# A change to a kernel

A Trainium2 kernel in raw Bass. Each change is traced through the code before it is run; then its result is given, and at the end why.

## The inputs

The reference program's inputs, by name, type and shape:

~~~text
L0_attn_a_hidden_states: float32 [2, 1024, 128]
L0_attn_a_norm_w: float32 [128]
L0_attn_a_W_in: float32 [128, 512]
L0_attn_a_conv_w: float32 [256, 1, 4]
L0_attn_a_W_x: float32 [256, 96]
L0_attn_a_W_dt: float32 [64, 256]
L0_attn_a_b_dt: float32 [256]
L0_attn_a_A_log: float32 [256, 16]
L0_attn_a_D_param: float32 [256]
L0_attn_a_W_out: float32 [256, 128]
L0_attn_b_W_query: float32 [128, 128]
L0_attn_b_W_key: float32 [128, 128]
L0_attn_b_W_value: float32 [128, 128]
L0_ffn_W1: float32 [128, 512]
L0_ffn_b1: float32 [512]
L0_ffn_quantum_phases: float32 [512]
L0_ffn_quantum_weights_real: float32 [512]
L0_ffn_quantum_weights_imag: float32 [512]
L0_ffn_W2: float32 [512, 128]
L0_ffn_b2: float32 [128]
~~~

## The kernel

This version passes the check below. Parts that the changes do not touch are left out, as marked.

~~~python
from contextlib import ExitStack
import numpy as np
import concourse.bass as bass
from concourse import mybir
ALU = mybir.AluOpType
ACT = mybir.ActivationFunctionType
AX_X = mybir.AxisListType.X
F32 = mybir.dt.float32
BF16 = mybir.dt.bfloat16
P = 128
BATCH, SEQ, D = 2, 1024, 128
TILES = SEQ // P
E, NST, RANK, KCONV = 256, 16, 64, 4
EH = E // P
F = 512
FC = F // P
CH = 512
NCH = SEQ // CH
TPC = CH // P
B3 = 96
SLOTS = 4
STEPS = NST * EH
NPT = 4
QK = float(1.0 / np.sqrt(D))
LN_EPS, RMS_EPS = 1e-5, 1e-6
ROUND = 1.5 * 2.0 ** 23
TWO_PI = 2.0 * np.pi
# ... lines 28 to 31 left out
PI_LO = float(np.nextafter(np.float32(np.pi), np.float32(0)))
ATANH = (2.0000000076817575, 0.6666632164139702, 0.4002459522991947, 0.27965157756134756, 0.28157778314218707)
I32 = mybir.dt.int32
ROOT_GUESS = 0x5f3759df
DA, BB, YY, SIDE = 0, 2, 3, 5
UP, SUM = 1, (0, 3)
TAIL = 13
def outs(name, k):
    return [(name + "_out", k, h) for h in range(EH)]
def convolved(k, h):
    return [("x", k, h, 0), ("x", k, h, 1)]
NORM_FIRST = [("norm", 0, p) for p in range(5)]
TURN_FIRST = [("turn", 0), ("turn", 1), ("turned", 0), ("turned", 1), ("norm", 0, 5)]
ALONE = (
# ... lines 46 to 52 left out
BESIDE = [
# ... lines 54 to 86 left out
HALVES = [("norm2", 0, 0), ("norm2", 0, 1), ("norm3", 0, 0), ("norm3", 0, 1), ("norm4", 0, 0), ("norm2", 1, 0),
          ("norm4", 0, 1), ("norm2", 1, 1), ("norm3", 1, 0), ("norm3", 1, 1), ("norm4", 1, 0), ("norm4", 1, 1)]
GROUPS = [h for h in HALVES if h[0] != "norm3"]
HT = TILES // 2
NORM_PARTS = 15
for _p in range(NORM_PARTS):
    BESIDE[25 + _p // 4].append(("half_norm", 0, _p))
def side_use(step):
    name, k = step[:2]
    if name == "half_turn":
        return [("half", k, 1)]
    if name in ("turn", "xdb", "b3"):
        return [(name, k, 1)]
    if name in ("z", "dt") or name == "x" and step[3] == 0:
        return [(f"{name}{step[2]}", k, 1)]
    return []
SIDE_USES = (
    sum((side_use(s) for s in TURN_FIRST + ALONE), [])
    + sum((side_use(s) for n in range(NST + 6) for s in BESIDE[n]), []) + [("out", 0, 1)]
    + sum((side_use(s) for n in range(NST + 6, 2 * NST) for s in BESIDE[n]), []) + [("out", 1, 1)]
    + [("half", 1, 1), ("half", 2, 1), ("qkv", (0, 0), 3), ("half", 3, 1), ("qkv", (0, 1), 3), ("out", 2, 1),
       ("half", 4, 1), ("half", 5, 1), ("out", 3, 1), ("half", 6, 1), ("half", 7, 1),
       ("half", 8, 1), ("qkv", (1, 0), 3), ("half", 9, 1), ("qkv", (1, 1), 3), ("half", 10, 1), ("half", 11, 1)]
)
FIRST, DONE = {}, {}
BANK, BEFORE = [], []
for _s, _b, _n in SIDE_USES:
    FIRST[_s, _b] = len(BANK)
    for _i in range(_n):
        _bank = SIDE + 2 if (_s, _b) == ("out", 2) else SIDE + (BANK[-1] - SIDE + 1) % 3 if BANK else SIDE
        BEFORE.append(len(BANK) - BANK[::-1].index(_bank) if _bank in BANK else 0)
        BANK.append(_bank)
    DONE[_s, _b] = len(BANK)
def build(nc, hidden, norm_w, w_in, conv_w, w_x, w_dt, b_dt, a_log, d_param, w_out,
          w_q, w_k, w_v, w1, b1, phases, q_real, q_imag, w2, b2, out):
    with ExitStack() as ctx:
        def sb(name, shape, dt=F32):
            return ctx.enter_context(nc.sbuf_tensor(name, shape, dt))
        def sem(name):
            return ctx.enter_context(nc.semaphore(name))
# ... lines 127 to 187 left out
        def as_slots(t):
            return t.rearrange("p h (s t) -> p (h s) t", t=CH)
# ... lines 190 to 195 left out
        def qT(b):
            return du[:, b, 0, :]
        def kT(b):
            return du[:, b, 1, :]
        c_dram = nc.dram_tensor("c_scratch", [BATCH, NST, SEQ], F32, kind="Internal").ap()
        ps = ctx.enter_context(nc.psum_tensor("ps", [P, 8, CH], F32))
# ... lines 202 to 216 left out
        side_filled = sem("side_filled")
        side_copied = sem("side_copied")
        xn_ready = sem("xn_ready")
        x1_ready = sem("x1_ready")
# ... lines 221 to 269 left out
            def __init__(self, eng, s):
                self.eng, self.s, self.n = eng, s, 0
            def add(self, ins):
                ins.then_inc(self.s, 1)
                self.n += 1
            def wait(self):
                self.eng.wait_ge(self.s, self.n)
            def link(self, ins):
                self.add(ins)
                self.wait()
        def is0(v):
            return isinstance(v, int) and v == 0
        x_dram = hidden.rearrange("b (t p) d -> b p t d", p=P)
        out_dram = out.rearrange("b (t p) d -> b p t d", p=P)
        def x_of(b):
            return x_tok[:, b * TILES:(b + 1) * TILES, :]
        def half_of(b, h):
            return x_of(b)[:, h * HT:(h + 1) * HT, :]
        def flat(ap):
            return ap.rearrange("p a t -> p (a t)")
        def cols(k):
            return slice(k % NCH * CH, (k % NCH + 1) * CH)
        def b3_full(k):
            return du[0:B3, k // NCH, 0, cols(k)]
        def xT_of(b):
            return xnT[:, b, KCONV - 1:]
# ... lines 296 to 299 left out
        N_SMALL, N_MAMBA, N_LATE = 5, 5, 9
        block = ctx.enter_context(nc.Block())
        @block.sync
        def _(sp):
# ... lines 304 to 307 left out
            sp.dma_start(wdt_sb[:, :], w_dt).then_inc(mamba_w_loaded, 16)
            sp.dma_start(wout_sb[:, :, :], w_out.rearrange("(p c) d -> p c d", c=EH)).then_inc(mamba_w_loaded, 16)
            sp.dma_start(convw_sb[:, :], conv_w.rearrange("e o k -> (e o k)").partition_broadcast(P)).then_inc(small_w_loaded, 16)
            sp.dma_start(a_sb[:, :, :], a_log.rearrange("(p c) n -> p c n", c=EH)).then_inc(small_w_loaded, 16)
            sp.dma_start(bdt_sb[:, :], b_dt.rearrange("(p c) -> p c", c=EH)).then_inc(small_w_loaded, 16)
            sp.dma_start(dpar_sb[:, :], d_param.rearrange("(p c) -> p c", c=EH)).then_inc(small_w_loaded, 16)
            sp.dma_start(theta[:, :], phases.rearrange("(p c) -> p c", c=FC)).then_inc(small_w_loaded, 16)
            sp.dma_start(x_of(1), x_dram[1]).then_inc(x_loaded[1], 16)
            for dst, src in ((b1_sb, b1), (wr_sb, q_real), (wi_sb, q_imag)):
                sp.dma_start(dst[:, :], src.rearrange("(p c) -> p c", c=FC)).then_inc(late_w_loaded, 16)
            sp.dma_start(b2_sb[:, :], b2.partition_broadcast(P)).then_inc(late_w_loaded, 16)
            sp.dma_start(w1_sb[:, :], w1).then_inc(late_w_loaded, 16)
            sp.dma_start(w2_sb[:, :, :], w2.rearrange("(p c) d -> p c d", c=FC)).then_inc(late_w_loaded, 16)
            for dst, src in ((wq_sb, w_q), (wk_sb, w_k), (wv_sb, w_v)):
                sp.dma_start(dst[:, :], src).then_inc(late_w_loaded, 16)
            for q in range(BATCH * NCH):
                b, c = q // NCH, q % NCH
                sp.wait_ge(side_copied, DONE["xdb", q])
                sp.dma_start(c_dram[b, :, c * CH:(c + 1) * CH], xdb[RANK + NST:RANK + 2 * NST, cols(q)]).then_inc(c_stored, 16)
                sp.wait_ge(c_stored, 16 * (q + 1))
                for g in range(NST // 2):
                    if q:
                        sp.wait_ge(prod_ready, STEPS * (q - 1) + 4 * (g + 1))
                    src = c_dram[b, 2 * g:2 * g + 2, c * CH:(c + 1) * CH].partition_broadcast(P)
                    sp.dma_start(c_all[:, 2 * g:2 * g + 2, :], src).then_inc(c_loaded, 16)
                    sp.wait_ge(c_loaded, 16 * (q * NST // 2 + g + 1))
            finals = [g for g in GROUPS if g[0] == "norm4"]
            for i, (_, b, h) in enumerate(finals):
                sp.wait_ge(x_final, i + 1)
                sp.dma_start(out_dram[b][:, h * HT:(h + 1) * HT, :], half_of(b, h)).then_inc(stored, 16)
            sp.wait_ge(stored, 16 * len(finals))
        @block.gpsimd
        def _(pool):
            chain = Chain(pool, pool_chain)
            g = nc.gpsimd
            g.memset(two[:, :], 2.0).then_inc(consts_made, 1)
            chain.link(g.memset(ident[:, :], 0.0))
            g.affine_select(out=ident[:, :], in_=ident[:, :], compare_op=ALU.not_equal, fill=1.0, base=0,
                            pattern=[[-1, P]], channel_multiplier=1).then_inc(consts_made, 1)
            chain.link(g.memset(wb3_sb[:, :, :], 0.0))
            pool.wait_ge(mamba_w_loaded, 16 * N_MAMBA)
            for part in range(3):
                ins = g.tensor_copy(wb3_sb[:, :, 32 * part:32 * part + NST], wx_sb[:, :, RANK:RANK + NST])
            ins.then_inc(wb3_ready, 1)
            chain.link(g.memset(bsel[:, :, :], 0.0))
            for part in range(3):
                ins = g.affine_select(out=bsel[:, :, :], in_=bsel[:, :, :], compare_op=ALU.not_equal, fill=1.0,
                                      base=-32 * part, pattern=[[-1, NST], [0, P]], channel_multiplier=1)
                if part < 2:
                    chain.link(ins)
            ins.then_inc(consts_made, 1)
            def products(q, i, r):
                k = i * (2 * NPT) + (q * STEPS + 2 * r)
                c_row = flat(c_all[:, bass.ds(i * NPT + r, 1), :])
                for h in range(EH):
                    if h == 0 and r % 2 == 0:
                        pool.wait_ge(c_loaded, i * 32 + (16 * (q * NST // 2 + r // 2 + 1)))
                    pool.wait_ge(h_ready, k + (h + 1))
                    if not (q == 0 and is0(i) and r < 2):
                        pool.wait_ge(y_added, k + (h + 1 - SLOTS))
                    if not isinstance(i, int):
                        pool.nop(nofuse=True)
                    sl = (2 * r + h) % SLOTS
                    g.tensor_tensor(prod[:, sl, :], hs[:, sl, :], c_row, ALU.mult).then_inc(prod_ready, 1)
            def key_tile(J, col, first):
                if not first:
                    pool.wait_ge(scores_ready, J)
                if not isinstance(J, int):
                    pool.nop(nofuse=True)
                g.tensor_copy(kstat[:, :], kT(0)[:, bass.ds(col, P)]).then_inc(kstat_ready, 1)
            def ffn(groups):
                for g_ in groups:
                    i = HALVES.index(GROUPS[g_])
                    xh = half_of(*GROUPS[g_][1:])
                    pool.wait_ge(xn_ready, 2 * BATCH + i + 1)
                    g.tensor_tensor(xh, xh, b2_sb[:, :].unsqueeze(1).to_broadcast([P, HT, D]), ALU.add).then_inc(x_added, 1)
                    for f in range(FC):
                        U = FC * g_ + f
                        sl = U % SLOTS
                        pool.wait_ge(whole_ready, U + 1)
                        g.tensor_tensor(jbuf[:, sl, :], turn[:, sl, :], jbuf[:, sl, :], ALU.subtract).then_inc(part_ready, 1)
            def step(name, k, *args):
                if name == "tail" and k >= NCH and args[0] == 12:
                    b = k // NCH
                    pool.wait_ge(delta_ready, k - NCH + 1)
                    g.tensor_tensor(du[:, b, :, cols(k)], delta[:, b, :, cols(k)], u[:, b, :, cols(k)], ALU.mult).then_inc(du_ready, 1)
            def beside(n):
                for st in BESIDE[n]:
                    step(*st)
            def add_ln(b):
                pool.wait_ge(x1_ready, b + 1)
                pool.wait_ge(xn_ready, 2 * b + 2)
                g.tensor_tensor(x_of(b), x_of(b), x1, ALU.add).then_inc(x_added, 1)
            add_ln(0)
            add_ln(1)
            for q in range(NCH):
                for n in range(NST):
                    products(q, n // NPT, n % NPT)
                    beside(NST * q + n)
            ffn((0, 1))
            pool.wait_ge(side_copied, DONE["qkv", (0, 1)])
            key_tile(0, 0, True)
            for q in range(NCH, 2 * NCH):
                def tile(i, first):
                    J = i + (q - NCH) * NPT
                    for r in range(NPT):
                        products(q, i, r)
                        if r == 1 and not (q == 2 * NCH - 1 and first == "last"):
                            key_tile(J + 1, i * P + ((q - NCH) * NPT * P + P), False)
                tile(0, "first")
                with pool.Fori(1, NST // NPT - 1) as i:
                    tile(i, "")
                tile(NST // NPT - 1, "last")
            ffn((2, 3, 4, 5))
            ffn((6, 7))
        @block.scalar
        def _(act):
            chain = Chain(act, act_chain)
            s = nc.scalar
            def exp_tables():
                s.preload_act_table_set("natural_log_exp_and_others")
            def silu_sin_tables():
                s.preload_act_table_set("silu_and_others")
            def copy_out(use, dsts, rows=P, bias=None, func=None):
                for t, dst in enumerate(dsts):
                    w = FIRST[use] + t
                    act.wait_ge(side_filled, w + 1)
                    src = ps[0:rows, BANK[w], :]
                    if func is not None:
                        s.activation(dst, src, func).then_inc(side_copied, 1)
                    elif bias is None:
                        s.copy(dst, src).then_inc(side_copied, 1)
                    else:
                        s.activation(dst, src, ACT.Identity, bias=bias).then_inc(side_copied, 1)
            def halves(ap):
                return [ap[:, t * CH:(t + 1) * CH] for t in range(2)]
            def half_turned(i):
                _, b, h = HALVES[i]
                copy_out(("half", i), [xT_of(b)[:, cols(h)]])
            def step(name, k, *args):
                b = k // NCH
                if name == "turned":
                    copy_out(("turn", k), [xT_of(b)[:, cols(k)]])
                elif name == "half_turned":
                    half_turned(k)
                elif name in ("x_out", "z_out"):
                    h = args[0]
                    copy_out((f"{name[0]}{h}", k), [(u if name == "x_out" else zs)[:, b, h, cols(k)]], func=ACT.Silu if k < NCH else None)
                elif name == "silu_tables":
                    silu_sin_tables()
                elif name == "exp_tables":
                    exp_tables()
                elif name == "silu":
                    act.wait_ge(side_copied, DONE["x1", k + 1])
                    silu_sin_tables()
                    s.activation(u[:, b, :, :], u[:, b, :, :], ACT.Silu).then_inc(u_ready, 1)
                    exp_tables()
                elif name == "xdb_out":
                    if k >= NCH:
                        act.wait_ge(c_stored, 16 * (k - NCH + 1))
                    copy_out(("xdb", k), [xdb[:, cols(k)]], rows=RANK + 2 * NST)
                elif name == "dt_out":
                    h = args[0]
                    if k >= NCH:
                        act.wait_ge(du_ready, k - NCH + 1)
                    copy_out((f"dt{h}", k), [ebuf[:, h, cols(k)]], bias=bdt_sb[:, h:h + 1])
                elif name == "b3_out":
                    copy_out(("b3", k), [b3_full(k)], rows=B3)
                elif name == "b3_high":
                    act.wait_ge(side_copied, DONE["b3", k])
                    s.copy(b3[:, b, cols(k)], b3_full(k)).then_inc(b3_high, 1)
                elif name == "b3_mid":
                    act.wait_ge(b3_rest_ready, k + 1)
                    s.copy(b3[32:64, b, cols(k)], b3_rest[32:64, :]).then_inc(b3_mid_ready, 1)
                    s.copy(b3_mid[64:96, :], b3_rest[64:96, :]).then_inc(b3_mid_ready, 1)
                elif name == "tail":
                    softplus(k, *args)
            def softplus(k, p):
                b, lo, hi = k // NCH, cols(k).start, cols(k).stop
                if p == 0:
                    act.wait_ge(side_copied, DONE["dt1", k])
                    chain.add(s.activation(sbuf_[:, :, lo:hi], ebuf[:, :, lo:hi], ACT.Abs))
                elif p == 1:
                    chain.wait()
                    act.wait_ge(relu_part, k + 1)
                    chain.add(s.activation(ebuf[:, :, lo:hi], sbuf_[:, :, lo:hi], ACT.Exp, scale=-1.0))
                elif p == 2:
                    chain.wait()
                    chain.add(s.activation(sbuf_[:, :, lo:hi], ebuf[:, :, lo:hi], ACT.Ln, bias=two[:, :]))
                elif p == 3:
                    chain.wait()
                    s.activation(sbuf_[:, :, lo:hi], sbuf_[:, :, lo:hi], ACT.Exp, scale=-1.0).then_inc(e_ready, 1)
                elif p == 5:
                    act.wait_ge(s_ready, k + 1)
                    s.activation(s2buf[:, :, lo:hi], sbuf_[:, :, lo:hi], ACT.Square).then_inc(s2_ready, 1)
            def beside(n):
                for st in BESIDE[n]:
                    step(*st)
            def decays(q, i, r):
                b, c = q // NCH, q % NCH
                k = i * (2 * NPT) + (q * STEPS + 2 * r)
                for h in range(EH):
                    if not (q == 0 and is0(i) and r == 0):
                        act.wait_ge(h_ready, k + (h - 1))
                    s.activation(ps[:, DA + h, :], delta[:, b, h, c * CH:(c + 1) * CH], ACT.Exp,
                                 scale=a_sb[:, h, bass.ds(i * NPT + r, 1)]).then_inc(dA_ready, 1)
                    if c == 0 and not (is0(i) and r == 0):
                        sl = (2 * r + h - 2) % SLOTS
                        s.copy(state[:, bass.ds(i * (2 * NPT) + (2 * r + h - 2), 1)], hs[:, sl, CH - 1:CH])
            def last_states(q):
                for j in range(STEPS - 2, STEPS):
                    act.wait_ge(h_ready, q * STEPS + j + 1)
                    chain.add(s.copy(state[:, j:j + 1], hs[:, j % SLOTS, CH - 1:CH]))
            def mamba_out(q):
                copy_out(("out", q), [y2[:, 0, :]])
            def ffn(groups, aside):
                units = [FC * g_ + f for g_ in groups for f in range(FC)]
                if groups[0] == 0:
                    s.activation(zs[:, 1, :, :], zs[:, 1, :, :], ACT.Silu).then_inc(z_ready, 1)
                def evict(U):
                    act.wait_ge(hid_in_psum, U + 1)
                    if U >= SLOTS:
                        act.wait_ge(q_ready, U - SLOTS + 1)
                    s.activation(hid[:, U % SLOTS, :], ps[:, UP + U % 2, :], ACT.Identity,
                                 bias=b1_sb[:, U % FC:U % FC + 1]).then_inc(hid_ready, 1)
                def turns(U):
                    act.wait_ge(arg_ready, U + 1)
                    s.activation(turn[:, U % SLOTS, :], tbuf[:, U % SLOTS, :], ACT.Identity, bias=rho_turns[:, U % FC:U % FC + 1],
                                 scale=INV_2PI).then_inc(turns_ready, 1)
                def sine(U):
                    act.wait_ge(part_ready, U + 1)
                    s.activation(sn[:, U % SLOTS, :], jbuf[:, U % SLOTS, :], ACT.Sin, scale=2 * PI_LO).then_inc(sin_ready, 1)
                def relu(U):
                    act.wait_ge(q_ready, U + 1)
                    s.activation(act_sb[:, U % SLOTS, :], act_sb[:, U % SLOTS, :], ACT.Relu).then_inc(act_ready, 1)
                for n in range(len(units) + 3):
                    aside(n)
                    if n < len(units):
                        evict(units[n])
                    if n >= 1 and n - 1 < len(units):
                        turns(units[n - 1])
                    if n >= 2 and n - 2 < len(units):
                        sine(units[n - 2])
                    if n >= 3:
                        relu(units[n - 3])
            def qkv_copies(b, h):
                copy_out(("qkv", (b, h)), [qT(b)[:, cols(h)], kT(b)[:, cols(h)], flat(vt[:, h * HT:(h + 1) * HT, :])])
            def probabilities(J, par, bank, reuse):
                act.wait_ge(negm_ready, J + 1)
                if reuse:
                    act.wait_ge(pT_in_psum, (J - reuse) * 2 + 2)
                    act.wait_ge(rinv_ready, J - reuse + 1)
                s.activation(pm[:, par, :], flat(ps[:, bank:bank + 2, :]), ACT.Exp, bias=negm[:, par:par + 1],
                             scale=QK, accum_out=rsum[:, par:par + 1]).then_inc(probs_ready, 1)
            def pT_copy(J, par, low, high, reuse):
                act.wait_ge(pT_in_psum, J * 2 + 1)
                if reuse:
                    act.wait_ge(attn_out, J - reuse + 1)
                s.copy(flat(pT[:, par, 0:4, :]), ps[:, low, :]).then_inc(pT_low, 1)
                if high is not None:
                    act.wait_ge(pT_in_psum, J * 2 + 2)
                    s.copy(flat(pT[:, par, 4:8, :]), ps[:, high, :]).then_inc(pT_high, 1)
            exp_tables()
            act.wait_ge(consts_made, 1)
            act.wait_ge(small_w_loaded, 16 * N_SMALL)
            s.activation(a_sb[:, :, :], a_sb[:, :, :], ACT.Exp).then_inc(a_exp, 1)
            silu_sin_tables()
            for st in TURN_FIRST:
                step(*st)
            act.wait_ge(trig_args, 1)
            s.activation(trig[:, 4:6, :], trig[:, 0:2, :], ACT.Sin).then_inc(trig_done, 1)
            for st in ALONE:
                step(*st)
            act.wait_ge(a_ready, 1)
            for q in range(NCH):
                act.wait_ge(du_ready, q + 1)
                for n in range(NST):
                    decays(q, n // NPT, n % NPT)
                    if q and n == 0:
                        last_states(q - 1)
                    beside(NST * q + n)
                    if q and n == 6:
                        mamba_out(q - 1)
            def aside(n):
                if n == 3:
                    mamba_out(1)
                elif n == 4:
                    half_turned(1)
            silu_sin_tables()
            ffn((0, 1), aside)
            exp_tables()
            half_turned(2)
            act.wait_ge(out_read, 1)
            act.wait_ge(du_ready, NCH + 1)
            decays(NCH, 0, 0)
            qkv_copies(0, 0)
            decays(NCH, 0, 1)
            half_turned(3)
            for q in range(NCH, 2 * NCH):
                act.wait_ge(du_ready, q + 1)
                def tile(i, first, first_tile, out_copy=False):
                    J = i + (q - NCH) * NPT
                    for r in range(NPT):
                        if not (first and r < 2):
                            decays(q, i, r)
                        if r == (3 if first else 2):
                            probabilities(J, 0, SIDE, 0 if first else 1)
                        if out_copy and r == 1:
                            mamba_out(q - 1)
                        if first and r == 0:
                            qkv_copies(0, 1)
                        if q > NCH and first_tile and r == 0:
                            last_states(q - 1)
                        if r == 3:
                            pT_copy(J, 0, SIDE, SIDE + 1, 0 if first else 1)
                tile(0, q == NCH, True)
                tile(1, False, False, q > NCH)
                with act.Fori(2, NST // NPT) as i:
                    tile(i, False, False)
            silu_sin_tables()
            half_turned(4)
            def aside(n):
                if n == 2:
                    half_turned(5)
                elif n == 4:
                    mamba_out(2 * NCH - 1)
                elif n == 7:
                    half_turned(6)
                elif n == 11:
                    half_turned(7)
                elif n == 18:
                    half_turned(8)
            ffn((2, 3, 4, 5), aside)
            exp_tables()
            qkv_copies(1, 0)
            half_turned(9)
            qkv_copies(1, 1)
            for par in range(2):
                probabilities(TILES + par, par, 2 * par, 2)
            with act.Fori(0, TILES // 2 - 1) as i:
                for par in range(2):
                    J = i * 2 + (TILES + par)
                    pT_copy(J, par, 4, None, 2)
                    probabilities(J + 2, par, 2 * par, 2)
            pT_copy(2 * TILES - 2, 0, 4, None, 2)
            silu_sin_tables()
            pT_copy(2 * TILES - 1, 1, 4, None, 2)
            half_turned(10)
            def aside(n):
                if n == 3:
                    half_turned(11)
            ffn((6, 7), aside)
        @block.vector
        def _(dve):
            chain = Chain(dve, dve_chain)
            v_ = nc.vector
            def root_part(k, dst, lo, hi):
                v, y, t = var_eps[:, lo:hi], rstd0[:, lo:hi], newton[:, lo:hi]
                chain.wait()
                if k == 0:
                    ins = v_.tensor_scalar(y.bitcast(I32), v.bitcast(I32), 1, None, ALU.arith_shift_right)
                elif k == 1:
                    ins = v_.tensor_scalar(y.bitcast(I32), y.bitcast(I32), -1, ROOT_GUESS, ALU.mult, ALU.add)
                elif k % 3 == 2:
                    ins = v_.scalar_tensor_tensor(t, y, -0.5, y, ALU.mult, ALU.mult)
                elif k % 3 == 0:
                    ins = v_.tensor_tensor(t, t, v, ALU.mult)
                else:
                    ins = v_.scalar_tensor_tensor(y if k < 10 else dst[:, lo:hi], t, 1.5, y, ALU.add, ALU.mult)
                chain.add(ins)
            def inverse_root(dst, lo, hi):
                for k in range(11):
                    root_part(k, dst, lo, hi)
                chain.wait()
            def moments_part(k, b, lo, hi):
                xb = x_of(b)
                if k < 2:
                    for t in range(lo, hi):
                        if k == 0:
                            chain.add(v_.bn_stats(stats[:, t, :], xb[:, t, :]))
                        else:
                            if t == lo:
                                chain.wait()
                            chain.add(v_.bn_aggr(mv[:, t, :], stats[:, t, :]))
                else:
                    chain.wait()
                    chain.add(v_.tensor_scalar(var_eps[:, lo:hi], mv[:, lo:hi, 1], LN_EPS, None, ALU.add))
            def moments(b, lo, hi):
                for k in range(3):
                    moments_part(k, b, lo, hi)
            def normalise(b, dst, scale, lo, hi, signal, every):
                for t in range(lo, hi):
                    ins = v_.tensor_scalar(dst[:, t, :], x_of(b)[:, t, :], mv[:, t, 0:1], scale[:, t:t + 1],
                                           ALU.subtract, ALU.mult)
                    if t % every == every - 1:
                        ins.then_inc(signal, 1)
            def half_norm(i, parts=range(NORM_PARTS)):
                _, b, h = HALVES[i]
                lo, hi = h * HT, (h + 1) * HT
                for k in parts:
                    if k < 3:
                        moments_part(k, b, lo, hi)
                    elif k < NORM_PARTS - 1:
                        root_part(k - 3, rstd, lo, hi)
                    else:
                        last = max([-1] + [j for j in range(i) if HALVES[j][2] == h])
                        dve.wait_ge(side_filled, DONE["half", last] if last >= 0 else DONE["turn", NCH + h])
                        chain.wait()
                        normalise(b, xn, rstd, lo, hi, xn_ready, HT)
            def norm_step(b, p):
# ... lines 718 to 725 left out
                elif p == 5:
                    dve.wait_ge(*((x_added, 1) if b else (wconv_ready, 1)))
                    normalise(b, x1, rstd, 0, TILES, x1_ready, TILES)
                elif p == 4:
# ... lines 730 to 748 left out
            def softplus(k, p):
                b, lo, hi = k // NCH, cols(k).start, cols(k).stop
                def cut(t):
                    return t[:, :, lo:hi]
                e, v1, v2 = cut(ebuf), cut(sbuf_), cut(s2buf)
                dl = delta[:, b, :, lo:hi]
                if p == 0:
                    dve.wait_ge(side_copied, DONE["dt1", k])
                    v_.tensor_scalar(dl, e, 0.0, None, ALU.max).then_inc(relu_part, 1)
                elif p == 4:
# ... lines 759 to 766 left out
                elif p in (8, 9, 10):
                    chain.wait()
                    for h in range(EH):
                        chain.add(v_.scalar_tensor_tensor(e[:, h, :], e[:, h, :], ATANH[10 - p], (v1 if p == 10 else v2)[:, h, :], ALU.add, ALU.mult))
                elif p == 11:
                    chain.wait()
                    ins = v_.tensor_tensor(dl, dl, e, ALU.add)
                    if k >= NCH:
                        ins.then_inc(delta_ready, 1)
                    else:
                        chain.add(ins)
                elif p == 12 and k < NCH:
                    chain.wait()
                    v_.tensor_tensor(du[:, b, :, lo:hi], dl, u[:, b, :, lo:hi], ALU.mult).then_inc(du_ready, 1)
            def beside(n):
                for st in BESIDE[n]:
                    step(*st)
            def drive(q, i, r):
                b, c = q // NCH, q % NCH
                for h in range(EH):
                    if h == 0:
                        dve.wait_ge(B_ready, i * NPT + (q * NST + r + 1))
                    if not (q == 0 and is0(i) and r < 2):
                        dve.wait_ge(h_ready, i * (2 * NPT) + (q * STEPS + 2 * r + h + 1 - SLOTS))
                    v_.tensor_tensor(dbu[:, (2 * r + h) % SLOTS, :], ps[:, BB, :], du[:, b, h, c * CH:(c + 1) * CH], ALU.mult)\
                        .then_inc(dbu_ready, 1)
            def scan(q, i, r):
                c = q % NCH
                k = i * (2 * NPT) + (q * STEPS + 2 * r)
                for h in range(EH):
                    sl = (2 * r + h) % SLOTS
                    dve.wait_ge(dbu_ready, k + (h + 1))
                    dve.wait_ge(dA_ready, k + (h + 1))
                    if not (q == 0 and is0(i) and r < 2):
                        dve.wait_ge(prod_ready, k + (h + 1 - SLOTS))
                    initial = 0.0 if c == 0 else state[:, bass.ds(i * (2 * NPT) + (2 * r + h), 1)]
                    v_.tensor_tensor_scan(hs[:, sl, :], ps[:, DA + h, :], dbu[:, sl, :], initial, ALU.mult, ALU.add)\
                        .then_inc(h_ready, 1)
            def first_drive(q):
                dve.wait_ge(du_ready, q + 1)
                drive(q, 0, 0)
            def scan_state(q, i, r):
                if not (isinstance(i, int) and i * NPT + r == NST - 1):
                    drive(q, i + (r + 1) // NPT, (r + 1) % NPT)
                scan(q, i, r)
            def gate(q):
                b, c = q // NCH, q % NCH
                dve.wait_ge(y_added, STEPS * (q + 1))
                if q >= NCH:
                    dve.wait_ge(z_ready, 1)
                for h in range(EH):
                    v_.tensor_tensor(y2[:, h, :], ps[:, YY + h, :], zs[:, b, h, c * CH:(c + 1) * CH], ALU.mult).then_inc(y2_ready, 1)
            def add_mamba(q):
                b, c = q // NCH, q % NCH
                dve.wait_ge(side_copied, DONE["out", q])
                dve.wait_ge(x_added, b + 1)
                xs = flat(x_of(b)[:, TPC * c:TPC * (c + 1), :])
                chain.link(v_.tensor_tensor(xs, y2[:, 0, :], xs, ALU.add))
            def ffn(groups, aside):
                units = [FC * g_ + f for g_ in groups for f in range(FC)]
                def arg(U):
                    sl, f = U % SLOTS, U % FC
                    dve.wait_ge(hid_ready, U + 1)
                    v_.tensor_scalar(tbuf[:, sl, :], hid[:, sl, :], 0.1, theta[:, f:f + 1], ALU.mult, ALU.add).then_inc(sum_ready, 1)
                def arg_less_theta(U):
                    sl, f = U % SLOTS, U % FC
                    dve.wait_ge(sum_ready, U + 1)
                    v_.tensor_scalar(tbuf[:, sl, :], tbuf[:, sl, :], theta[:, f:f + 1], None, ALU.subtract).then_inc(arg_ready, 1)
                def whole_turns(U):
                    sl = U % SLOTS
                    dve.wait_ge(turns_ready, U + 1)
                    v_.tensor_scalar(jbuf[:, sl, :], turn[:, sl, :], ROUND, ROUND, ALU.add, ALU.subtract).then_inc(whole_ready, 1)
                def quantum(U):
                    sl, f = U % SLOTS, U % FC
                    dve.wait_ge(sin_ready, U + 1)
                    if U >= SLOTS:
                        dve.wait_ge(act_used, U - SLOTS + 1)
                    v_.scalar_tensor_tensor(act_sb[:, sl, :], sn[:, sl, :], coef[:, f:f + 1], hid[:, sl, :], ALU.mult, ALU.add)\
                        .then_inc(q_ready, 1)
                def add_out(g_):
                    norm, b, h = GROUPS[g_]
                    dve.wait_ge(act_used, FC * (g_ + 1))
                    dve.wait_ge(x_added, BATCH + g_ + 1)
                    xs = flat(half_of(b, h))
                    v_.tensor_tensor(xs, ps[:, SUM[g_ % 2], :], xs, ALU.add).then_inc(out_read, 1)
                    dve.wait_ge(out_read, g_ + 1)
                    if norm == "norm4":
                        v_.engine_nop().then_inc(x_final, 1)
                n_units = len(units)
                for n in range(n_units + 5):
                    aside(n, 0)
                    if n < n_units:
                        arg(units[n])
                    aside(n, 1)
                    if n >= 1 and n - 1 < n_units:
                        whole_turns(units[n - 1])
                    aside(n, 2)
                    if n >= 2 and n - 2 < n_units:
                        quantum(units[n - 2])
                    aside(n, 3)
                    if n < n_units:
                        arg_less_theta(units[n])
                    if n >= 5 and units[n - 5] % FC == FC - 1:
                        add_out(units[n - 5] // FC)
            def row_max(J, par, bank):
                dve.wait_ge(scores_ready, J + 1)
                v_.tensor_reduce(mx[:, par:par + 1], flat(ps[:, bank:bank + 2, :]), AX_X, ALU.max).then_inc(mx_ready, 1)
                dve.wait_ge(mx_ready, J + 1)
                v_.tensor_scalar(negm[:, par:par + 1], mx[:, par:par + 1], -QK, None, ALU.mult).then_inc(negm_ready, 1)
            def invert_sum(J, par, reuse):
                dve.wait_ge(probs_ready, J + 1)
                if reuse:
                    dve.wait_ge(attn_added, J - reuse + 1)
                v_.reciprocal(rinv[:, par:par + 1], rsum[:, par:par + 1]).then_inc(rinv_ready, 1)
            def add_attention(J, par, bank):
                dve.wait_ge(rinv_ready, J + 1)
                dve.wait_ge(attn_out, J + 1)
                xs = flat(x_tok[:, bass.ds(J, 1), :])
                v_.scalar_tensor_tensor(xs, ps[:, bank, 0:D], rinv[:, par:par + 1], xs, ALU.mult, ALU.add).then_inc(attn_added, 1)
# ... lines 886 to 933 left out
            def aside(n, j):
                if j:
                    return
                if n == 1:
                    gate(NCH - 1)
                elif n == 3:
                    add_mamba(NCH - 1)
                    half_norm(1)
                elif n == 9:
                    half_norm(2, range(0, 2))
                elif n == 10:
                    half_norm(2, range(2, NORM_PARTS))
# ... lines 946 to 950 left out
            for q in range(NCH, 2 * NCH):
                def tile(i, first, first_tile, last):
                    J = i + (q - NCH) * NPT
                    for r in range(1 if first else 0, NPT):
                        scan_state(q, NST // NPT - 1 if last else i, r)
                        if last and q > NCH:
                            if r == 2:
                                add_mamba(q - 1)
                            parts = range(8 * (r % 2), min(8 * (r % 2) + 8, NORM_PARTS - r // 2))
                            half_norm(4 + r // 2, parts)
                        if q > NCH and first_tile and r == 1:
                            gate(q - 1)
                        if r == (2 if first else 1):
                            row_max(J, 0, SIDE)
                        if r == 2 and not first:
                            add_attention(J - 1, 0, SIDE + 2)
                        if r == 3:
                            invert_sum(J, 0, 0 if first else 1)
                tile(0, q == NCH, True, False)
                with dve.Fori(1, NST // NPT - 1) as i:
# ... lines 971 to 974 left out
            def norm_aside(i, turn0, n, j, rate=1):
                k = (n - turn0) * 4 + j
                if k >= 0:
                    half_norm(i, range(min(rate * k, NORM_PARTS), min(rate * (k + 1), NORM_PARTS)))
            def aside(n, j):
                if (n, j) == (0, 0):
                    half_norm(5, [NORM_PARTS - 1])
                    add_attention(TILES - 1, 0, SIDE + 2)
                    dve.wait_ge(attn_added, TILES)
                elif (n, j) == (1, 0):
                    gate(2 * NCH - 1)
                elif (n, j) == (4, 3):
                    add_mamba(2 * NCH - 1)
                for i, turn0 in ((6, 1), (7, 5), (8, 13)):
                    norm_aside(i, turn0, n, j)
            ffn((2, 3, 4, 5), aside)
            half_norm(9)
            def turned(J, par):
                dve.wait_ge(pT_in_psum, J * 2 + 2)
                dve.wait_ge(attn_out, J - 1)
                v_.tensor_copy(flat(pT[:, par, 4:8, :]), ps[:, 5, :]).then_inc(pT_high, 1)
                invert_sum(J, par, 2)
            for par in range(2):
                row_max(TILES + par, par, 2 * par)
            with dve.Fori(0, TILES // 2 - 1) as i:
                for par in range(2):
                    J = i * 2 + (TILES + par)
# ... lines 1002 to 1013 left out
            def aside(n, j):
                norm_aside(11, 0, n, j, 2)
            ffn((6, 7), aside)
        @block.tensor
        def _(pe):
            mm = nc.tensor.matmul
            def side_bank(use, t):
                w = FIRST[use] + t
                if BEFORE[w]:
                    pe.wait_ge(side_copied, BEFORE[w])
                return BANK[w]
            def half_turn(i):
                h = HALVES[i][2]
                pe.wait_ge(xn_ready, 2 * BATCH + i + 1)
                bank = side_bank(("half", i), 0)
                for t in range(HT):
                    ins = nc.tensor.transpose(ps[:, bank, t * P:(t + 1) * P], xn[:, h * HT + t, :], ident[:, :])
                ins.then_inc(side_filled, 1)
            def step(name, k, *args):
# ... lines 1033 to 1041 left out
                elif name == "x":
                    h, part = args
                    use = (f"x{h}", k)
                    if h == 0 and part == 0:
                        pe.wait_ge(side_copied, DONE["turn", k])
                    bank = BANK[FIRST[use]] if part else side_bank(use, 0)
                    for tap in (2 * part, 2 * part + 1):
                        ins = mm(ps[:, bank, :], wconv_v[:, tap, h, :], xnT[:, b, tap + c * CH:tap + (c + 1) * CH],
# ... lines 1050 to 1056 left out
                elif name in ("xdb", "b3"):
                    if name == "xdb":
                        pe.wait_ge(*((u_ready, 1) if k >= NCH else (side_copied, DONE["x1", k])))
                    elif k == 0:
                        pe.wait_ge(wb3_ready, 1)
                    w, rows = (wx_sb, RANK + 2 * NST) if name == "xdb" else (wb3_sb, B3)
                    bank = side_bank((name, k), 0)
                    for h in range(EH):
                        ins = mm(ps[0:rows, bank, :], w[:, h, :], u[:, b, h, cols(k)], start=(h == 0), stop=(h == EH - 1))
                    ins.then_inc(side_filled, 1)
                elif name == "dt":
                    h = args[0]
                    if h == 0:
                        pe.wait_ge(side_copied, DONE["xdb", k])
                    mm(ps[:, side_bank((f"dt{h}", k), 0), :], wdt_v[:, h, :], xdb[0:RANK, cols(k)], start=True, stop=True)\
                        .then_inc(side_filled, 1)
            def beside(n):
                for st in BESIDE[n]:
                    step(*st)
            def b_row(q, i, r):
                b, c = q // NCH, q % NCH
                if not (q == 0 and is0(i) and r == 0):
                    pe.wait_ge(dbu_ready, i * (2 * NPT) + (q * STEPS + 2 * r))
                mm(ps[:, BB, :], flat(bsel[:, bass.ds(i * NPT + r, 1), :]), b3[:, b, c * CH:(c + 1) * CH],
                   start=True, stop=True).then_inc(B_ready, 1)
            def y_sum(q, i, r):
                for h in range(EH):
                    pe.wait_ge(prod_ready, i * (2 * NPT) + (q * STEPS + 2 * r + h + 1))
                    mm(ps[:, YY + h, :], ident[:, :], prod[:, (2 * r + h) % SLOTS, :], start=is0(i) and r == 0, stop=True,
                       skip_group_check=True).then_inc(y_added, 1)
            def y_of_u(q, h):
                b, c = q // NCH, q % NCH
                mm(ps[:, YY + h, :], diag_d[:, h, :], u[:, b, h, c * CH:(c + 1) * CH], start=False, stop=True, skip_group_check=True)
            def first_b_row(q):
                pe.wait_ge(b3_ready, q + 1)
                b_row(q, 0, 0)
            def scan_state(q, i, r):
                state_n = i * NPT + r if isinstance(i, int) else None
                if state_n == 0:
                    if q == 0:
# ... lines 1097 to 1106 left out
                if state_n != 0:
                    y_sum(q, i - (1 if r == 0 else 0), (r - 1) % NPT)
                elif q % NCH:
                    y_sum(q - 1, NST // NPT - 1, NPT - 1)
            def project_y(q):
                pe.wait_ge(y2_ready, EH * (q + 1))
                if q >= NCH:
                    pe.wait_ge(attn_added, (q - NCH + 1) * NPT)
                bank = side_bank(("out", q), 0)
                for i in range(TPC):
                    for h in range(EH):
                        ins = mm(ps[:, bank, i * D:(i + 1) * D], y2[:, h, i * P:(i + 1) * P], wout_sb[:, h, :],
                                 start=(h == 0), stop=(h == EH - 1), skip_group_check=True)
                ins.then_inc(side_filled, 1)
            def ffn(groups, aside):
                units = [FC * g_ + f for g_ in groups for f in range(FC)]
                def up(U):
                    _, b, h = GROUPS[U // FC]
                    if U >= 2:
                        pe.wait_ge(hid_ready, U - 1)
                    if U % FC == 0:
                        pe.wait_ge(side_copied, DONE["half", HALVES.index(GROUPS[U // FC])])
                    mm(ps[:, UP + U % 2, :], w1_v[:, U % FC, :], xT_of(b)[:, cols(h)], start=True, stop=True).then_inc(hid_in_psum, 1)
                def down(U):
                    g_, f = U // FC, U % FC
                    pe.wait_ge(act_ready, U + 1)
                    if f == 0 and g_ >= 2:
                        pe.wait_ge(out_read, g_ - 1)
                    for i in range(TPC):
                        ins = mm(ps[:, SUM[g_ % 2], i * D:(i + 1) * D], act_sb[:, U % SLOTS, i * P:(i + 1) * P], w2_sb[:, f, :],
                                 start=(f == 0 and i == 0), stop=(f == FC - 1), skip_group_check=True)
                    ins.then_inc(act_used, 1)
                up(units[0])
                up(units[1])
                for n in range(len(units) + 4):
                    if n >= 4:
                        down(units[n - 4])
                    aside(n)
                    if n + 2 < len(units):
                        up(units[n + 2])
            def qkv(b, h, q=True, kv=True):
                pe.wait_ge(side_copied, DONE["half", HALVES.index(("norm3", b, h))])
                use = ("qkv", (b, h))
                for j, w in enumerate((wq_sb, wk_sb)):
                    if kv if j else q:
                        mm(ps[:, side_bank(use, j), :], w[:, :], xT_of(b)[:, cols(h)], start=True, stop=True).then_inc(side_filled, 1)
                if not kv:
                    return
                bank = side_bank(use, 2)
                for t in range(HT):
                    ins = mm(ps[:, bank, t * D:(t + 1) * D], xT_of(b)[:, (h * HT + t) * P:(h * HT + t + 1) * P], wv_sb[:, :],
                             start=True, stop=True, skip_group_check=True)
                ins.then_inc(side_filled, 1)
            def scores(kt, b, bank, halves=(0, 1)):
                for t in halves:
                    ins = mm(ps[:, bank + t, :], kt, qT(b)[:, t * CH:(t + 1) * CH], start=True, stop=True)
                if 1 in halves:
                    ins.then_inc(scores_ready, 1)
            def turn_probs(J, par, banks, reuse):
                pe.wait_ge(probs_ready, J + 1)
                for t in range(2):
                    if reuse:
                        pe.wait_ge(pT_low if t == 0 else pT_high, J)
                    for i in range(4):
                        ins = nc.tensor.transpose(ps[:, banks + t, i * P:(i + 1) * P], pm[:, par, (4 * t + i) * P:(4 * t + i + 1) * P], ident[:, :])
                    ins.then_inc(pT_in_psum, 1)
            def p_v(J, par, bank, reuse):
                pe.wait_ge(pT_low, J + 1)
                pe.wait_ge(pT_high, J + 1)
                if reuse == 1:
                    pe.wait_ge(rinv_ready, J + 1)
                elif reuse:
                    pe.wait_ge(attn_added, J - reuse + 1)
                for i in range(TILES):
                    ins = mm(ps[:, bank, 0:D], pT[:, par, i, :], vt[:, i, :], start=(i == 0), stop=(i == TILES - 1))
                ins.then_inc(attn_out, 1)
            pe.wait_ge(consts_made, 2)
            pe.wait_ge(mamba_w_loaded, 16 * N_MAMBA)
            pe.wait_ge(win_scaled, 1)
            pe.wait_ge(wconv_ready, 1)
            for st in TURN_FIRST + ALONE:
                step(*st)
            pe.wait_ge(consts_made, 3)
            pe.wait_ge(diag_ready, EH)
            for q in range(NCH):
                for n in range(NST):
                    scan_state(q, n // NPT, n % NPT)
                    beside(NST * q + n)
                    if q and n == 5:
                        project_y(q - 1)
            pe.wait_ge(late_w_loaded, 16 * N_LATE)
            pe.wait_ge(h_ready, STEPS * NCH)
            def aside(n):
                if n == 0:
                    y_sum(NCH - 1, NST // NPT - 1, NPT - 1)
                elif n == 1:
                    project_y(NCH - 1)
                elif n == 2:
                    half_turn(1)
            ffn((0, 1), aside)
            half_turn(2)
            pe.wait_ge(hid_ready, 2 * FC)
            first_b_row(NCH)
            qkv(0, 0)
            scan_state(NCH, 0, 0)
            half_turn(3)
            pe.wait_ge(out_read, 2)
            for q in range(NCH, 2 * NCH):
                def tile(i, first, first_tile):
                    J = i + (q - NCH) * NPT
                    for r in range(NPT):
                        if not (first and r == 0):
                            scan_state(q, i, r)
                        if r == 1 and not first:
                            if q > NCH:
                                pe.wait_ge(side_copied, DONE["out", NCH] if not first_tile else DONE["qkv", (0, 1)])
                            p_v(J - 1, 0, SIDE + 2, 1)
                        if first and r == 0:
                            qkv(0, 1)
                            pe.wait_ge(side_copied, DONE["qkv", (0, 1)])
                        if r == 0:
                            pe.wait_ge(kstat_ready, J + 1)
                            if not first:
                                pe.wait_ge(pT_high, J)
                            scores(kstat[:, :], 0, SIDE)
                        if r == (3 if first else 2):
                            turn_probs(J, 0, SIDE, 0)
                        if r == 3 and q > NCH and first_tile:
                            project_y(q - 1)
                tile(0, q == NCH, True)
                with pe.Fori(1, NST // NPT - 1) as i:
                    tile(i, False, False)
                tile(NST // NPT - 1, False, False)
            p_v(TILES - 1, 0, SIDE + 2, 1)
            half_turn(4)
            pe.wait_ge(h_ready, STEPS * NCH * BATCH)
            def aside(n):
                if n == 0:
                    y_sum(2 * NCH - 1, NST // NPT - 1, NPT - 1)
                    half_turn(5)
                elif n == 2:
                    project_y(2 * NCH - 1)
                elif n == 5:
                    half_turn(6)
                elif n == 9:
                    half_turn(7)
                elif n == 17:
                    half_turn(8)
            ffn((2, 3, 4, 5), aside)
            qkv(1, 0)
            def scores1(j, halves=(0, 1)):
                if j >= 2:
                    pe.wait_ge(probs_ready, TILES + j - 1)
                scores(kT(1)[:, j * P:(j + 1) * P], 1, 2 * (j % 2), halves)
            pe.wait_ge(hid_ready, 6 * FC)
            pe.wait_ge(out_read, 6)
            pe.wait_ge(side_copied, FIRST["qkv", (1, 0)] + 2)
            for j in range(2):
                scores1(j, (0,))
            half_turn(9)
            qkv(1, 1, kv=False)
            pe.wait_ge(side_copied, FIRST["qkv", (1, 1)] + 1)
            for j in range(2):
                scores1(j, (1,))
            qkv(1, 1, q=False)
            pe.wait_ge(side_copied, DONE["qkv", (1, 1)])
            for j in range(TILES):
                turn_probs(TILES + j, j % 2, 4, True)
                if j + 2 < TILES:
                    scores1(j + 2)
                if j == TILES - 1:
                    pe.wait_ge(attn_added, TILES + j)
                    half_turn(10)
                p_v(TILES + j, j % 2, 6 + j % 2, 2)
            def aside(n):
                if n == 2:
                    half_turn(11)
            ffn((6, 7), aside)
_INS = ['L0_attn_a_hidden_states', 'L0_attn_a_norm_w', 'L0_attn_a_W_in', 'L0_attn_a_conv_w', 'L0_attn_a_W_x',
        'L0_attn_a_W_dt', 'L0_attn_a_b_dt', 'L0_attn_a_A_log', 'L0_attn_a_D_param', 'L0_attn_a_W_out',
        'L0_attn_b_W_query', 'L0_attn_b_W_key', 'L0_attn_b_W_value', 'L0_ffn_W1', 'L0_ffn_b1',
        'L0_ffn_quantum_phases', 'L0_ffn_quantum_weights_real', 'L0_ffn_quantum_weights_imag', 'L0_ffn_W2', 'L0_ffn_b2']
_OUTS = [((BATCH, SEQ, D), 'float32')]
def kernel(**inputs):
    import concourse.bacc as _bacc
    from concourse.bass_utils import run_bass_kernel_spmd as _run
    nc = _bacc.Bacc("TRN2", target_bir_lowering=False, num_devices=1)
    arrays, args = {}, []
    for name in _INS:
        a = np.ascontiguousarray(inputs[name])
        arrays[f"in_{name}_dram"] = a
        args.append(nc.dram_tensor(f"in_{name}_dram", a.shape, mybir.dt.from_np(a.dtype), kind="ExternalInput").ap())
    for i, (shape, dtype) in enumerate(_OUTS):
        args.append(nc.dram_tensor(f"out_{i}_dram", shape, mybir.dt.from_np(np.dtype(dtype)), kind="ExternalOutput").ap())
    build(nc, *args)
    r = _run(nc, [arrays], core_ids=[0])
    return tuple(r.results[0][f"out_{i}_dram"] for i in range(len(_OUTS)))[0]
~~~

## The check

Each version is built for the chip and then run in the instruction-level simulator with its race detector on. The run must end, and the outputs must be finite and agree with the reference within bounds. A version can fail by a data race, a semaphore race, a deadlock, NaN or inf, wrong values, a read of memory that it has not written, or a refusal by the build. The simulator fills memory that was never written with NaN and refuses most reads of bytes that still belong to an earlier tile.

## Change 1, to the kernel above

~~~diff
--- before.py
+++ after.py
@@ -614,7 +614,7 @@
                             probabilities(J, 0, SIDE, 0 if first else 1)
                         if out_copy and r == 1:
                             mamba_out(q - 1)
-                        if first and r == 0:
+                        if first and r == 2:
                             qkv_copies(0, 1)
                         if q > NCH and first_tile and r == 0:
                             last_states(q - 1)
@@ -1221,10 +1221,10 @@
                             if q > NCH:
                                 pe.wait_ge(side_copied, DONE["out", NCH] if not first_tile else DONE["qkv", (0, 1)])
                             p_v(J - 1, 0, SIDE + 2, 1)
-                        if first and r == 0:
+                        if first and r == 1:
                             qkv(0, 1)
                             pe.wait_ge(side_copied, DONE["qkv", (0, 1)])
-                        if r == 0:
+                        if r == (1 if first else 0):
                             pe.wait_ge(kstat_ready, J + 1)
                             if not first:
                                 pe.wait_ge(pT_high, J)
~~~

### Trace

1. Hunk 1, scalar queue, `tile(0, q == NCH, True)`: `qkv_copies(0, 1)` moves from r=0 to r=2. It reads three side banks, writes qT(0), kT(0) (both in `du[:, 0]`) and `vt`, waits on `side_filled` and raises `side_copied`. Hunk 2a, tensor queue, same tile: `qkv(0, 1)` and its `side_copied` wait move from r=0 to r=1. Hunk 2b: for the first tile the `kstat_ready` wait and `scores(kstat, 0, SIDE)` move from r=0 to r=1. Other tiles keep r=0.

2. Constants. STEPS = NST * EH = 16 * 2 = 32 and NCH = 2, so at q = NCH = 2 the count base is q * STEPS = 64. The 32 products of each of q=0 and q=1 leave `prod_ready` at 64 when the second batch begins.

3. Hunk 1, scalar order at q=2. Before the loop: `decays(NCH, 0, 0)`, `qkv_copies(0, 0)`, `decays(NCH, 0, 1)`, `half_turned(3)`. In the tile, r=0 and r=1 now issue nothing of note; r=2 issues `decays(2, 0, 2)` and then `qkv_copies(0, 1)`. With k = 64 + 4 = 68, `decays` waits `h_ready` 67 for h=0 and 68 for h=1, so the copies now stand behind the scans of state 1. Can those scans be done before the copies? `scan(2, 0, 1)` on the vector queue waits `prod_ready` at k + (h + 1 - SLOTS) with k=66: 63 and 64, already met. It also needs `dbu_ready` 67 and 68 and `dA_ready` 67 and 68, the latter from `decays(NCH, 0, 1)`, issued earlier. `scan_state(2, 0, 1)` puts `drive(2, 0, 2)` before that scan, needing `B_ready` 2*16 + 2 + 1 = 35, the row of state 2. That row comes from the tensor queue; its call sits among the lines left out of `scan_state`, so this path stays open.

4. Hunk 2a, tensor order at q=2. Before the loop: `first_b_row(NCH)`, `qkv(0, 0)`, `scan_state(NCH, 0, 0)`, `half_turn(3)`, `out_read` 2. In the tile, r=0 skips `scan_state`, and neither changed condition holds. At r=1 the order is `scan_state(2, 0, 1)`, then `qkv(0, 1)`, the `side_copied` wait and the scores. Previously `qkv(0, 1)` preceded `scan_state(2, 0, 1)`.

5. What does `scan_state(2, 0, 1)` wait for? Printed: `if state_n != 0: y_sum(q, i - (1 if r == 0 else 0), (r - 1) % NPT)`. Here state_n = 1, so it calls `y_sum(2, 0, 0)`, whose first line is `pe.wait_ge(prod_ready, ...)` with 0 + 64 + 0 + 0 + 1 = 65 for h=0 and 66 for h=1. By contrast, `scan_state(NCH, 0, 0)` has state_n = 0 and q % NCH = 0, so it calls no `y_sum`.

6. Who makes `prod_ready` 65? Only `products(2, 0, 0)` on gpsimd. Its queue runs `ffn((0, 1))`, then `pool.wait_ge(side_copied, DONE["qkv", (0, 1)])`, then `key_tile(0, 0, True)`, and only then the q=2 loop. Could anything else supply the 65th increment? Other `prod_ready` increments would have to come from `g.tensor_tensor(prod...)` calls, and exactly 64 precede that wait.

7. Could `side_copied` reach `DONE["qkv", (0, 1)]` without `qkv(0, 1)`? The count covers all three of its uses in `SIDE_USES`. The scalar copies wait `side_filled` w + 1 in order, and the fills for those positions come from `qkv(0, 1)` on the tensor queue, behind the `prod_ready` 65 wait. Later side uses also come later in that queue. No other fill can stand in.

8. The cycle: tensor `y_sum(2, 0, 0)` waits for gpsimd; gpsimd waits for three scalar copies; these wait for fills that the tensor queue has not issued. The Trainium skill's architecture page gives each engine its own instruction stream, synchronised only through semaphores, so a stopped stream cannot pass its wait to reach `qkv(0, 1)`. The open path of step 3 does not matter to this cycle.

9. Hunk 2b: `kstat_ready` 1 comes from `key_tile(0, 0, True)`, behind the same gpsimd wait, and is never reached. For J=0 the moved scores still precede `turn_probs` in program order, and `row_max` on the vector queue waits for `scores_ready`, so no separate fault appears first.

10. Weighing: the wait at `prod_ready` 65 is unsatisfiable on every schedule and depends on printed lines alone. Operands and shapes are unchanged, so a refusal has no visible cause. The forecast is a hang at the first tile of the second batch's state scan.

Verdict before the run: it deadlocks (chance of passing: 2 in 100).

### Result

The version deadlocked.

~~~text
DeadlockException: Deadlock detected!
simulate(): machine quiescent with 27 timeline(s) still parked — deadlock:
  core 0 I-1281: parked on SemWait { wait: SyncWait { sync_type: semaphore, id: 116, ant_name: Some("side_filled"), wait_mode: sem_ge_imm, wait_value: Some(46), wait_reg: None }, receive_overhead_ns: 8 }
  core 0 I-150: parked on SemWait { wait: SyncWait { sync_type: semaphore, id: 140, ant_name: Some("prod_ready"), wait_mode: sem_ge_imm, wait_value: Some(68), wait_reg: None }, receive_overhead_ns: 0 }
  core 0 I-3002: parked on SemWait { wait: SyncWait { sync_type: semaphore, id: 140, ant_name: Some("prod_ready"), wait_mode: sem_ge_imm, wait_value: Some(65), wait_reg: None }, receive_overhead_ns: 7 }
[cut]
~~~

## Trying a fix

Steps 5 to 8 found this: `prod_ready` 65 is the wait of `y_sum(2, 0, 0)`, `side_filled` 46 likely the first copy of `qkv_copies(0, 1)`, and `prod_ready` 68 the sync queue. `key_tile(0, 0, True)` reads only columns 0 to 127, so the copies of `qkv(0, 0)` suffice.

~~~diff
--- before.py
+++ after.py
@@ -406,5 +406,5 @@
                     beside(NST * q + n)
             ffn((0, 1))
-            pool.wait_ge(side_copied, DONE["qkv", (0, 1)])
+            pool.wait_ge(side_copied, DONE["qkv", (0, 0)])
             key_tile(0, 0, True)
             for q in range(NCH, 2 * NCH):
~~~

The copies of `qkv(0, 0)` precede the loop, so gpsimd reaches `products(2, 0, 0)` and frees the tensor queue for `qkv(0, 1)`. Later key tiles wait for `scores_ready`, whose first increment follows the tensor queue's wait for `qkv(0, 1)`, so columns from 512 stay ordered. Early increments of `side_copied` all come from the scalar queue in order. The remaining risk is a buffer sharing memory with `kstat`, or a wait in left-out lines. Chance of passing: 88 in 100.

The patched version passed the check.

The run confirms the cure: with gpsimd waiting for `DONE["qkv", (0, 0)]`, the moved calls stay where the change put them and the kernel ends; it was not run on a chip. Nothing of the change is given up. For the later key tiles the direct wait is replaced by the chain through `scores_ready`. Reading 46 as the first fill of `qkv(0, 1)` rests on left-out lines of `ALONE` and `BESIDE`. The message names no queue for `prod_ready` 65, and `scan(2, 0, 2)` on the vector queue waits for the same count; on either reading the 65th product is held back by the same gpsimd wait.

## Why change 1 failed

The deciding rule is that an in-order queue cannot pass a parked wait, as the architecture page's separate instruction streams imply. Before the change, `qkv(0, 1)` stood ahead of the first `y_sum` of the second batch, so the wait on gpsimd could always be met.

By the code, a chip would hang too: the semaphore cycle holds on every schedule. Not run on a chip.

The trace in hindsight. The forecast was right. Steps 5 to 8 decided it and hold. Step 3 left the `B_ready` 35 row on unprinted lines of `scan_state`; the verdict did not use it. The patched version's pass shows that nothing on that open path, nor the scalar copies' new place behind the scans of state 1, stops the kernel.

To carry over. When a producer call is moved later on one in-order queue, check every wait it now stands behind, and whether another engine holds back that wait's increment until the moved call's own result arrives.
